# A change to a kernel

A Trainium2 kernel in raw Bass. Each change is traced through the code before it is run; then its result is given, and at the end why.

## The inputs

From the reference program:

~~~python
kernel_name = 'mk_gnn_resnorm_d4_gnn_r32_b39a66'
~~~

The reference program's inputs, by name, type and shape:

~~~text
x: float32 [3125, 256]
src: int32 [53125]
dst: int32 [53125]
edge_attr_8: float32 [53125, 8]
edge_weight: float32 [53125]
L0_gnn_W: float32 [4, 64, 256]
L0_gnn_attn: float32 [4, 128]
L1_gnn_W_in: float32 [256, 256]
L1_gnn_b_in: float32 [256]
L1_gnn_W1: float32 [3, 256, 256]
L1_gnn_b1: float32 [3, 256]
L1_gnn_g1: float32 [3, 256]
L1_gnn_be1: float32 [3, 256]
L1_gnn_W2: float32 [3, 256, 256]
L1_gnn_b2: float32 [3, 256]
L1_gnn_g_out: float32 [3, 256]
L1_gnn_b_out: float32 [3, 256]
L2_gnn_W: float32 [256, 256]
L2_gnn_b: float32 [256]
L3_gnn_W: float32 [256, 256]
L3_gnn_b: float32 [256]
~~~

## The kernel

This version passes the check below. Parts that the changes do not touch are left out, as marked.

~~~python
import concourse.bass as bass
from concourse import mybir
from contextlib import ExitStack, contextmanager
F32 = mybir.dt.float32
I32 = mybir.dt.int32
BF16 = mybir.dt.bfloat16
U32 = mybir.dt.uint32
ALU = mybir.AluOpType
ACT = mybir.ActivationFunctionType
AX = mybir.AxisListType
P = 128
N = 3125
E = 53125
D = 256
H, OUT = 4, 64
LAYERS = 3
KC = D // P
# ... lines 18 to 23 left out
RING = 4
BPC = 4
BPI = RING * BPC
GROUP = 2 * P
SHIFT = GROUP.bit_length() - 1
BPG = GROUP // P
GPC = BPC // BPG
GPI = RING * GPC
# ... lines 32 to 37 left out
HW = OUT + 1
HZ = H * HW
AW = HZ + 1
PARTS = 3
ZW = AW + PARTS * H // 2
LROWS = P * EC + GROUP
AWAY = -1.0e6
NEG = -2.0 ** 100
SLOPE = 0.01
# ... lines 47 to 53 left out
AHEAD = 3
# ... lines 55 to 61 left out
class Chain:
    def __init__(self, engine, sem):
        self.engine, self.sem, self.n = engine, sem, 0
# ... lines 65 to 67 left out
    def wait(self):
        self.engine.wait_ge(self.sem, self.n)
    def step(self, instruction):
        self(instruction)
        self.wait()
def build(nc, A):
# ... lines 74 to 87 left out
    with ExitStack() as outer:
        def sb(name, shape, dt=F32, where=outer):
            return where.enter_context(nc.sbuf_tensor(name, shape, dt))
# ... lines 91 to 93 left out
        iota = sb("iota", [P, P])
# ... lines 95 to 149 left out
        before = sb("before", [P, P], F32, pre)
# ... lines 151 to 189 left out
        def positions(last, ahead, sizes, pos):
# ... lines 191 to 200 left out
            last.wait()
            last.step(nc.vector.tensor_copy(pos[:, :], pos_f[:, :]))
        def count_tiles(last, counts):
# ... lines 204 to 206 left out
            last.wait()
        with ExitStack() as ps, stage(
            "s_cleared", "s_edges", "s_const", "s_pool", "s_chain", "s_dve", "s_pe", "s_x", "s_attr",
        ) as ((s_cleared, s_edges, s_const, s_pool, s_chain, s_dve, s_pe, s_x, s_attr), block):
# ... lines 211 to 213 left out
            def _(sp):
                def load(name, to, first):
                    sp.dma_start(to[0:EFULL, :], A[name][first:EFULL * EC + first].rearrange("(p c) -> p c", c=EC)).then_inc(s_edges, 16)
                    sp.dma_start(to[EFULL:EFULL + 1, 0:ETAIL - first],
                                 A[name][EFULL * EC + first:E].rearrange("(p c) -> p c", p=1)).then_inc(s_edges, 16)
# ... lines 219 to 232 left out
            def _(pool):
                nc.gpsimd.memset(ident[:, :], 0.0).then_inc(s_pool, 1)
                nc.gpsimd.memset(before[:, :], 1.0).then_inc(s_pool, 1)
# ... lines 236 to 293 left out
        with ExitStack() as ps, stage("s_chain", "s_staged", "s_scat0", "s_scat1", "s_seen", "s_dve", "s_pe", "s_copied") as (
                (s_chain, s_staged, s_scat0, s_scat1, s_seen, s_dve, s_pe, s_copied), block):
            s_scat = (s_scat0, s_scat1)
            sums2 = ps.enter_context(nc.psum_tensor("sums2", [P, 2, 32], F32))
            rec_stage = sb("rec_stage", [P, 2, SU, REC], F32, ps)
            pos_stage = sb("pos_stage", [P, 2, SU], U32, ps)
            pos_dst = sb("pos_dst", [P, EC], U32, ps)
# ... lines 301 to 310 left out
            def _(dve):
                with dve.If(is_unordered(dve)):
# ... lines 313 to 316 left out
                    def copy(col, h):
                        nc.vector.tensor_scalar(rec_stage[:, h, :, :], rec_dst[:, bass.ds(col, SU), :], 1.0, None, ALU.mult).then_inc(s_staged, 1)
                        nc.vector.tensor_scalar(pos_stage[:, h, :], pos_dst[:, bass.ds(col, SU)], 1.0, None, ALU.mult).then_inc(s_staged, 1)
# ... lines 320 to 326 left out
            def _(pe):
                with pe.If(is_unordered(pe)):
                    pe.wait_ge(s_dve, 1)
                    nc.tensor.matmul(sums2[:, 0, 0:NT + 1], before[:, :], count_dst[:, :], start=True, stop=True)
                    nc.tensor.matmul(sums2[:, 1, 0:NT + 1], every[:, :], count_dst[:, :], start=True, stop=True).then_inc(s_pe, 1)
            @block.gpsimd
            def _(pool):
                with pool.If(is_unordered(pool)):
                    with pool.Fori(0, SITER) as it:
                        for h in range(2):
                            pool.wait_ge(s_staged, it * 4 + 2 * h + 2)
                            pool.sem_inc(s_seen, 1)
                            for j in range(SU):
                                pool.indirect_dma_start(list_dst_d, bass.IndirectOffsetOnAxis(ap=pos_stage[:, h, j:j + 1], axis=0),
# ... lines 341 to 343 left out
        def load_by_dst(engine, first, count, s_rows):
            with engine.Fori(0, count // 4) as i:
                for j in range(4):
                    g = i * 4 + (first + j)
                    row = engine.value_load(row_by_dst[0:1, bass.ds(g, 1)], min_val=0, max_val=E)
                    engine.dma_start(list_dst[:, bass.ds(g * BPG, BPG), :],
                                     list_dst_d[bass.ds(row, GROUP), :].rearrange("(p b) w -> p b w", p=P)).then_inc(s_rows, 16)
        def layer_norm(dve, last, act_sem, sqrt_sem):
            for t in range(NT):
                last(nc.vector.bn_stats(stats[:, t, :], x[:, t, :]))
            last.wait()
            for t in range(NT):
                last(nc.vector.bn_aggr(meanvar[:, t, :], stats[:, t, :]))
            last.wait()
# ... lines 358 to 360 left out
            for t in range(NT):
                last(nc.vector.tensor_scalar(x[:, t, :], x[:, t, :], meanvar[:, t, 0:1], rstd[:, t:t + 1],
                                             ALU.subtract, ALU.mult))
            last.wait()
        def to_feature_major(source, s_out):
            with ExitStack() as ps, stage("s_turned", "s_copied") as ((s_turned, s_copied), block):
                turned = [ps.enter_context(nc.psum_tensor(f"turned{i}_{s_out}", [P, 4 * P], F32)) for i in range(4)]
                units = [(k, t, min(4, NT - t)) for t in range(0, NT, 4) for k in range(KC)]
                @block.tensor
                def _(pe):
                    for n, (k, t0, nt) in enumerate(units):
                        if n >= 4:
                            pe.wait_ge(s_copied, n - 3)
                        for t in range(nt):
                            last = nc.tensor.transpose(turned[n % 4][:, t * P:(t + 1) * P],
# ... lines 376 to 378 left out
                def _(act):
                    for n, (k, t0, nt) in enumerate(units):
                        act.wait_ge(s_turned, n + 1)
                        nc.scalar.activation(xT[:, k, t0 * P:(t0 + nt) * P], turned[n % 4][:, 0:nt * P],
                                             ACT.Copy).then_inc(s_copied, 1)
        def project(tag, loads, width, finish, table, table_width):
            with ExitStack() as ps, stage("s_w", "s_prod", "s_fin", "s_stored") as ((s_w, s_prod, s_fin, s_stored), block):
                prod = [ps.enter_context(nc.psum_tensor(f"prod{i}_{tag}", [P, 512], F32)) for i in range(4)]
# ... lines 387 to 413 left out
        def aggregate(tag, edges, tile_of_group, weighted):
            BANKS = 8
            with ExitStack() as ps, stage("s_index", "s_seen", "s_gath0", "s_gath1", "s_gath2", "s_gath3", "s_select",
                                          "s_sum", "s_added") as (
                    (s_index, s_seen, *s_gath, s_select, s_sum, s_added), block):
                total = [ps.enter_context(nc.psum_tensor(f"total{i}_{tag}", [P, 512], F32)) for i in range(BANKS)]
                @block.scalar
                def _(act):
                    with act.Fori(0, ITER) as it:
                        for r in range(RING):
                            act.wait_ge(s_sum, it * GPI + (r + 1) * GPC)
                            nc.scalar.activation(slot_node[:, r, 0:BPC], edges[:, bass.ds(it * BPI + r * BPC, BPC), 0],
                                                 ACT.Copy).then_inc(s_index, 1)
                @block.gpsimd
                def _(pool):
                    with pool.Fori(0, ITER) as it:
                        for r in range(RING):
                            pool.wait_ge(s_index, it * RING + (r + 1))
                            pool.sem_inc(s_seen, 1)
                            for j in range(BPC):
                                pool.indirect_dma_start(gathered[:, r, j, 0:D], None, node_d,
                                                        bass.IndirectOffsetOnAxis(ap=slot_node[:, r, j:j + 1], axis=0)
                                                        ).then_inc(s_gath[r], 16)
                @block.tensor
                def _(pe):
                    pe.sem_inc(s_sum, GPI)
                    with pe.Fori(0, ITER) as it:
                        for r in range(RING):
                            pe.wait_ge(s_gath[r], it * (16 * BPC) + 16 * BPC)
                            pe.wait_ge(s_select, it * BPI + (r + 1) * BPC)
                            for g in range(r * GPC, (r + 1) * GPC):
                                pe.wait_ge(s_added, it * GPI + (g + 1 + GPI - BANKS))
                                for b in range(BPG):
                                    j = (g - r * GPC) * BPG + b
                                    last = nc.tensor.matmul(total[g % BANKS][:, 0:D], select[:, r, j, :], gathered[:, r, j, 0:D],
                                                            start=b == 0, stop=b == BPG - 1)
                                last.then_inc(s_sum, 1)
                @block.vector
                def _(dve):
                    def one_hots(it, r):
                        dve.wait_ge(s_sum, it * GPI + (r + 1) * GPC)
                        for j in range(BPC):
                            at = edges[:, bass.ds(it * BPI + (r * BPC + j), 1), :]
                            if weighted:
                                one = nc.vector.tensor_scalar(select[:, r, j, :], iota[:, :], at[:, 0, 1:2], at[:, 0, 2:3],
                                                              ALU.is_equal, ALU.mult)
                            else:
                                one = nc.vector.tensor_scalar(select[:, r, j, :], iota[:, :], at[:, 0, 1:2], None, ALU.is_equal)
                            one.then_inc(s_select, 1)
                    def add(it, r):
                        for g in range(r * GPC, (r + 1) * GPC):
                            group = it * GPI + g
                            t = dve.value_load(tile_of_group[0:1, bass.ds(group, 1)], min_val=0, max_val=TRASH)
                            dve.wait_ge(s_sum, group + (GPI + 1))
                            dve.wait_ge(s_added, group + GPI)
                            nc.vector.tensor_tensor(acc[:, bass.ds(t, 1), 0:D], total[g % BANKS][:, 0:D],
                                                    acc[:, bass.ds(t, 1), 0:D], ALU.add).then_inc(s_added, 1)
                    dve.sem_inc(s_added, GPI)
                    with dve.Fori(0, ITER) as it:
                        for r in range(RING):
                            one_hots(it, r)
                            if r:
                                add(it, r - 1)
                        add(it, RING - 1)
        first_table(nc, A, stage, locals())
        pre.close()
        gathered = sb("gathered", [P, RING, BPC, ZW])
        select = sb("select", [P, RING, BPC, P])
# ... lines 482 to 486 left out
        def h0_rows(t, prod):
            if t is None:
                return acc
            return nc.vector.tensor_tensor(acc[:, t, 0:D], prod[:, 0:D], brow[:, :], ALU.add)
# ... lines 491 to 510 left out
        def rows4(t, prod):
            if t is None:
                return acc
            return nc.vector.tensor_scalar(acc[:, t, 0:D], prod[:, 0:D], dinv[:, t:t + 1], None, ALU.mult)
# ... lines 515 to 523 left out
def residual_norm(nc, stage, v, tag, acc, how):
    x, brow, dinv, rstd, meanvar, eps, big = (v[n] for n in ("x", "brow", "dinv", "rstd", "meanvar", "eps", "big"))
    A = v["A"]
    with stage("s_chain", "s_bias", "s_var", "s_std", "s_pre", "s_tanh") as ((s_chain, s_bias, s_var, s_std, s_pre, s_tanh), block):
# ... lines 528 to 547 left out
        def _(dve):
# ... lines 549 to 551 left out
            if how is None:
                last.step(nc.vector.tensor_tensor(x[:, :, :], x[:, :, :], acc[:, 0:NT, 0:D], ALU.add))
            if how == "unit":
                for t in range(NT):
                    last(nc.vector.tensor_tensor(acc[:, t, 0:D], acc[:, t, 0:D], brow[:, :], ALU.add))
                last.wait()
                for t in range(NT):
                    last(nc.vector.tensor_scalar(acc[:, t, 0:D], acc[:, t, 0:D], 0.0, None, ALU.max))
                last.wait()
                last.step(nc.vector.tensor_tensor(big[:, 0:NT, 0:D], acc[:, 0:NT, 0:D], acc[:, 0:NT, 0:D], ALU.mult))
# ... lines 562 to 566 left out
                for t in range(NT):
                    last(nc.vector.scalar_tensor_tensor(x[:, t, :], acc[:, t, 0:D], rstd[:, t:t + 1], x[:, t, :],
                                                        ALU.mult, ALU.add))
                last.wait()
                dve.sem_inc(s_tanh, 1)
            if how == "tanh":
                for t in range(NT):
                    last(nc.vector.scalar_tensor_tensor(acc[:, t, 0:D], acc[:, t, 0:D], dinv[:, t:t + 1], brow[:, :],
                                                        ALU.mult, ALU.add))
                    last.wait()
                    dve.sem_inc(s_pre, 1)
                for t in range(NT):
                    dve.wait_ge(s_tanh, t + 1)
                    last(nc.vector.scalar_tensor_tensor(x[:, t, :], acc[:, t, 0:D], v["zero_mean"][:, 0:1], x[:, t, :],
                                                        ALU.add, ALU.add))
                last.wait()
            v["layer_norm"](dve, last, s_var, s_std)
def layer_mlp(nc, A, stage, v):
# ... lines 585 to 587 left out
    with ExitStack() as own:
        bstats = sb(f"bstats{l}", [P, KC, len(CHUNKS), 6], F32, own)
        bmv = sb(f"bmv{l}", [P, KC, 2], F32, own)
        scale = sb(f"bscale{l}", [P, KC], F32, own)
# ... lines 592 to 594 left out
        for m, (src, dst) in enumerate(((xT, hT), (hT, xT))):
            with ExitStack() as ps, stage("s_w", "s_prod", "s_out", "s_stat", "s_std", "s_chain", "s_coef", "s_vec") as (
                    (s_w, s_prod, s_out, s_stat, s_std, s_chain, s_coef, s_vec), block):
                prod = [ps.enter_context(nc.psum_tensor(f"mlp{l}{m}{i}", [P, NCOL], F32)) for i in range(4)]
# ... lines 599 to 618 left out
                def _(act):
                    act.wait_ge(s_vec, 16 * 3 * KC)
                    for u, (c, n, f) in enumerate(units):
                        act.wait_ge(s_prod, u + 1)
                        nc.scalar.activation(dst[:, f, c:c + n], prod[u % 4][:, 0:n], ACT.Identity,
                                             bias=column[:, 3 * m, f:f + 1]).then_inc(s_out, 1)
                    act.wait_ge(s_stat, 1)
                    nc.scalar.activation(scale[:, :], bmv[:, :, 1], ACT.Sqrt, bias=v["eps"][:, 0:1]).then_inc(s_std, 1)
                    act.wait_ge(s_coef, 1)
                    for f in range(KC):
                        nc.scalar.activation(dst[:, f, :], dst[:, f, :], ACT.Relu, bias=shift[:, f:f + 1], scale=scale[:, f:f + 1])
                @block.vector
                def _(dve):
# ... lines 632 to 637 left out
                    last.wait()
                    for f in range(KC):
                        last(nc.vector.bn_aggr(bmv[:, f, :], bstats[:, f, :, :]))
                    last.wait()
                    dve.sem_inc(s_stat, 1)
                    dve.wait_ge(s_std, 1)
                    last.step(nc.vector.reciprocal(scale[:, :], scale[:, :]))
                    last.step(nc.vector.tensor_tensor(scale[:, :], scale[:, :], column[:, 3 * m + 1, :], ALU.mult))
                    last.step(nc.vector.tensor_tensor(shift[:, :], bmv[:, :, 0], scale[:, :], ALU.mult))
                    last.step(nc.vector.tensor_tensor(shift[:, :], column[:, 3 * m + 2, :], shift[:, :], ALU.subtract))
                    dve.sem_inc(s_coef, 1)
        with ExitStack() as ps, stage("s_turned", "s_copied", "s_stored") as ((s_turned, s_copied, s_stored), block):
            turned = [ps.enter_context(nc.psum_tensor(f"back{l}{i}", [P, 2, D], F32)) for i in range(4)]
            units = [(t, min(2, NT - t)) for t in range(0, NT, 2)]
            @block.tensor
            def _(pe):
                for n, (t0, nt) in enumerate(units):
                    if n >= 4:
                        pe.wait_ge(s_copied, n - 3)
                    for t in range(nt):
                        for k in range(KC):
                            last = nc.tensor.transpose(turned[n % 4][:, t, k * P:(k + 1) * P],
# ... lines 660 to 662 left out
            def _(act):
                for n, (t0, nt) in enumerate(units):
                    act.wait_ge(s_turned, n + 1)
                    nc.scalar.activation(acc[:, t0:t0 + nt, 0:D], turned[n % 4][:, 0:nt, :], ACT.Copy).then_inc(s_copied, 1)
# ... lines 667 to 673 left out
def first_table(nc, A, stage, v):
    sb, rows, z_d, xT, big, acc, w_sb, w2_sb, dst_score, pos_src = (
        v[n] for n in ("sb", "rows", "z_d", "xT", "big", "acc", "w_sb", "w2_sb", "dst_score", "pos_src"))
    with ExitStack() as ps, ExitStack() as small, stage(
            "s_zero", "s_load", "s_prod", "s_weights", "s_row", "s_ready", "s_stored", "s_rows", "s_chain", "s_dve",
            "s_pe", "s_parts") as (
            (s_zero, s_load, s_prod, s_weights, s_row, s_ready, s_stored, s_rows, s_chain, s_dve, s_pe, s_parts), block):
        a_diag = sb("a_diag", [P, KC, 2 * H], F32, small)
        rest = sb("rest", [P, NT, H], F32, small)
        score_w = ps.enter_context(nc.psum_tensor("score_w", [P, KC, 2 * H], F32))
        prod = [ps.enter_context(nc.psum_tensor(f"z_prod{i}", [P, 512], F32)) for i in range(3)]
        sums = ps.enter_context(nc.psum_tensor("sums3", [P, 2, 32], F32))
        totals = ps.enter_context(nc.psum_tensor("totals", [P, 8], F32))
        wide = [ps.enter_context(nc.psum_tensor(f"wide_b{i}", [P, 512], F32)) for i in range(2)]
        heads = w_sb[:, :, 0:HZ].rearrange("p k (h o) -> p k h o", h=H)
        parts = big[:, :, AW:ZW].bitcast(BF16)
        scores = big[:, :, 0:HZ].rearrange("p t (h o) -> p t h o", h=H)[:, :, :, OUT]
        @block.sync
        def _(sp):
# ... lines 693 to 695 left out
            for h in range(H):
                at = (h * OUT) % P
                for side in range(2):
                    c = side * H + h
                    sp.dma_start(a_diag[at:at + OUT, h * OUT // P, c:c + 1],
                                 A["L0_gnn_attn"][0, side * OUT:(side + 1) * OUT].rearrange("(p a) -> p a", a=1)).then_inc(s_load, 16)
            for k in range(KC):
                sp.dma_start(xT[:, k, 0:N], A["xT"][k * P:(k + 1) * P, :]).then_inc(s_load, 16)
                sp.dma_start(heads[:, k, :, 0:OUT],
# ... lines 705 to 711 left out
        def _(pool):
            nc.gpsimd.memset(a_diag[:, :, :], 0.0).then_inc(s_zero, 1)
            nc.gpsimd.memset(xT[:, :, N:NPAD], 0.0).then_inc(s_zero, 1)
            nc.gpsimd.memset(big[:, :, HZ:AW], 1.0).then_inc(s_zero, 1)
# ... lines 716 to 718 left out
        def _(pe):
# ... lines 720 to 726 left out
            for t in range(NT):
                if t >= 3:
                    pe.wait_ge(s_row, t - 2)
                for k in range(KC):
                    last = nc.tensor.matmul(prod[t % 3][:, 0:HZ + H], xT[:, k, t * P:(t + 1) * P], w_sb[:, k, :],
# ... lines 732 to 734 left out
            nc.tensor.matmul(sums[:, 0, 0:NT + 1], v["before"][:, :], v["count_src"][:, :], start=True, stop=True)
# ... lines 736 to 739 left out
        def _(act):
            act.wait_ge(s_prod, 1)
            nc.scalar.activation(heads[:, :, :, OUT], score_w[:, :, 0:H], ACT.Copy)
            nc.scalar.activation(w_sb[:, :, HZ:HZ + H], score_w[:, :, H:2 * H], ACT.Copy).then_inc(s_weights, 1)
            for t in range(NT):
                act.wait_ge(s_prod, t + 2)
                nc.scalar.activation(dst_score[:, t, :], prod[t % 3][:, HZ:HZ + H], ACT.Copy)
                nc.scalar.activation(big[:, t, 0:HZ], prod[t % 3][:, 0:HZ], ACT.Copy).then_inc(s_row, 1)
            v["load_by_dst"](act, 0, GROUPS // 2, s_rows)
        @block.vector
        def _(dve):
            last = Chain(dve, s_chain)
            v["tile_numbers"](last, v["key_src"], v["tile_f"])
            last(nc.vector.scalar_tensor_tensor(v["rec_src"][:, :, 1], v["tile_f"][:, :], -float(P), v["rec_src"][:, :, 1],
                                                ALU.mult, ALU.add))
            v["count_tiles"](last, v["count_src"])
            dve.wait_ge(s_row, NT)
            first = scores
            for i in range(PARTS):
                to = parts[:, :, i * H:(i + 1) * H]
                last.step(nc.vector.tensor_copy(to, first))
                if i < PARTS - 1:
                    last.step(nc.vector.tensor_tensor(rest[:, :, :], first, to, ALU.subtract))
                    first = rest[:, :, :]
# ... lines 764 to 767 left out
            last.step(nc.vector.tensor_scalar(sizes_i[:, :], sums[:, 1, 0:NT + 1], float(GROUP - 1), None, ALU.add))
            last.step(nc.vector.tensor_scalar(sizes_i[:, :], sizes_i[:, :], SHIFT, None, ALU.logical_shift_right))
            last.step(nc.vector.tensor_scalar(sizes[:, :], sizes_i[:, :], float(GROUP), None, ALU.mult))
# ... lines 771 to 774 left out
            last.step(nc.vector.scalar_tensor_tensor(pos_src[:, :], slot_p[:, :], float(BLOCKS + SPARE), slot_b[:, :],
                                                     ALU.mult, ALU.add))
            v["tables"](last, step, v["tile_by_src"], totals[0:NT, 0:1], totals[0:NT, 1:2], wide)
            dve.wait_ge(s_rows, 16 * GROUPS)
            at = v["list_dst"][:, :, 1].rearrange("p (g b) -> p g b", b=BPG)
            last.step(nc.vector.tensor_tensor(at, at, v["key_by_dst"][:, :].rearrange("p (g b) -> p g b", b=1).broadcast_to(
                [P, GROUPS, BPG]), ALU.subtract))
def attention(nc, A, stage, v):
    sb, z_d, x, acc, ident, iota, gathered, select, slot_node, dst_score = (
        v[n] for n in ("sb", "z_d", "x", "acc", "ident", "iota", "gathered",
                       "select", "slot_node", "dst_score"))
    edges, dinv, rec_src, pos_src = v["list_dst"], v["dinv"], v["rec_src"], v["pos_src"]
    tile_of_group = v["tile_by_dst"]
    with ExitStack() as own:
        node_state = sb("node_state", [P, NT + 1, 2 * H], F32, own)
        raise_to = sb("raise_to", [P, 2 * H], F32, own)
        pick = sb("pick", [P, H, P], BF16, own)
        ident4 = sb("ident4", [P, H, P], BF16, own)
        ident_b = sb("ident_b", [P, P], BF16, own)
        pick_col = sb("pick_col", [P, H], F32, own)
        miss = sb("miss", [P, 4, GROUP], BF16, own)
        select_t = sb("select_t", [P, 2, GROUP], F32, own)
        one = sb("one", [P, 1], F32, own)
        neg = sb("neg", [P, 1], F32, own)
        score_t = sb("score_t", [P, 2, GROUP], BF16, own)
        block_top = sb("block_top", [P, H], F32, own)
        node_side = sb("node_side", [P, 2 * H], F32, own)
        raised = sb("raised", [P, H], F32, own)
        keep = sb("keep", [P, 4, H], F32, own)
        logit = sb("logit", [P, 2, BPG, H], F32, own)
        logit2 = sb("logit2", [P, BPG, H], F32, own)
        rec_stage = sb("rec_stage_src", [P, 2, SB, REC], F32, own)
        pos_stage = sb("pos_stage_src", [P, 2, SB], U32, own)
        with stage("s_init") as ((s_init,), block):
            @block.vector
            def _(dve):
                last = Chain(dve, s_init)
                nc.vector.tensor_copy(node_state[:, :, 0:H], dst_score[:, :, :])
                nc.vector.memset(node_state[:, :, H:2 * H], NEG * SLOPE)
                nc.vector.memset(raise_to[:, :], NEG)
                nc.vector.memset(score_t[:, :, :], 0.0)
                nc.vector.memset(one[:, :], 1.0)
                nc.vector.memset(neg[:, :], NEG)
                nc.vector.tensor_copy(ident_b[:, :], ident[:, :])
                nc.vector.tensor_copy(ident4[:, :, :], ident[:, :].rearrange("p (a m) -> p a m", a=1).broadcast_to([P, H, P]))
                last.step(nc.vector.tensor_tensor(pick_col[:, :], ident[:, 0:H], ident[:, H:2 * H], ALU.add))
                last.step(nc.vector.tensor_tensor(pick_col[:, :], pick_col[:, :], ident[:, 2 * H:3 * H], ALU.add))
                last.step(nc.vector.tensor_copy(pick[:, :, :], pick_col[:, :].rearrange("p (h m) -> p h m", m=1).broadcast_to([P, H, P])))
        names = ("s_index", "s_seen", "s_gath0", "s_gath1", "s_gath2", "s_gath3", "s_hot", "s_miss", "s_turned", "s_score_t",
                 "s_miss_t", "s_masked_t", "s_chain", "s_top", "s_nodes", "s_keep", "s_select_t", "s_side", "s_logit", "s_exp", "s_row",
                 "s_sum", "s_scaled", "s_added", "s_stage0", "s_stage1", "s_scat0", "s_scat1")
        with ExitStack() as ps, stage(*names) as (
                (s_index, s_seen, s_gath0, s_gath1, s_gath2, s_gath3, s_hot, s_miss, s_turned, s_score_t,
                 s_miss_t, s_masked_t, s_chain, s_top, s_nodes, s_keep, s_select_t, s_side, s_logit, s_exp, s_row,
                 s_sum, s_scaled, s_added, s_stage0, s_stage1, s_scat0, s_scat1), block):
            s_gath, s_stage, s_scat = (s_gath0, s_gath1, s_gath2, s_gath3), (s_stage0, s_stage1), (s_scat0, s_scat1)
# ... lines 831 to 837 stand in the diff
                    engine.wait_ge(sem, value)
            def place_of(g):
                g = g % GPI
                return g // GPC, (g % GPC) * BPG
            def turns(engine, body):
                body(0, first=True, last=False)
                with engine.Fori(1, ITER - 1) as it:
                    body(it, first=False, last=False)
                body(ITER - 1, first=False, last=True)
            @block.sync
            def _(sp):
                def load(i, h):
                    col = i * (2 * SB) + h * SB
                    sp.dma_start(rec_stage[:, h, :, :], rec_src[:, bass.ds(col, SB), :]).then_inc(s_stage[h], 16)
                    sp.dma_start(pos_stage[:, h, :], pos_src[:, bass.ds(col, SB)]).then_inc(s_stage[h], 16)
                for h in range(2):
                    load(0, h)
                with sp.Fori(1, SPAIRS) as i:
                    for h in range(2):
                        sp.wait_ge(s_scat[h], i * (16 * SB))
                        load(i, h)
            @block.gpsimd
            def _(pool):
                def turn(it, h, pair):
                    for r in range(RING):
                        pool.wait_ge(s_index, it * RING + (r + 1))
                        pool.sem_inc(s_seen, 1)
                        for j in range(BPC):
                            pool.indirect_dma_start(gathered[:, r, j, 0:ZW], None, z_d,
                                                    bass.IndirectOffsetOnAxis(ap=slot_node[:, r, j:j + 1], axis=0)
                                                    ).then_inc(s_gath[r], 16)
                        if pair is not None:
                            if r == 0:
                                pool.wait_ge(s_stage[h], pair * 32 + 32)
                                pool.sem_inc(s_seen, 1)
                            for j in range(r * SG, (r + 1) * SG):
                                pool.indirect_dma_start(
                                    v["list_src_d"], bass.IndirectOffsetOnAxis(ap=pos_stage[:, h, j:j + 1], axis=0),
                                    rec_stage[:, h, j, :], None).then_inc(s_scat[h], 16)
                turn(0, 0, None)
                with pool.Fori(0, SPAIRS) as pair:
                    for h in range(2):
                        turn(pair * 2 + (h + 1), h, pair)
                for it in range(2 * SPAIRS + 1, ITER):
                    turn(it, 0, None)
                for h in range(2):
                    pool.wait_ge(s_scat[h], 16 * SB * SPAIRS)
            @block.scalar
            def _(act):
                def index(it, r):
                    nc.scalar.activation(slot_node[:, r, :], edges[:, bass.ds(it * BPI + r * BPC, BPC), 0],
                                         ACT.Copy).then_inc(s_index, 1)
                def copy_scores(it, g):
                    n = it * GPI + g
                    act.wait_ge(s_turned, n + 1)
                    wait(act, s_masked_t, n - 1)
                    nc.scalar.activation(score_t[0:PARTS * H, g % 2, :], turned[0:PARTS * H, 0:GROUP], ACT.Copy).then_inc(s_score_t, 1)
                def make_miss(it, g):
                    n = it * GPI + g
                    r, b0 = place_of(g)
                    act.wait_ge(s_hot, n + 1)
                    wait(act, s_masked_t, n - 3)
                    nc.scalar.activation(miss[:, g % 4, :].rearrange("p (b m) -> p b m", m=P), select[:, r, b0:b0 + BPG, :], ACT.Identity,
                                         scale=-NEG, bias=neg[:, 0:1]).then_inc(s_miss, 1)
                def copy_miss(it, g):
                    n = it * GPI + g
                    act.wait_ge(s_miss_t, n + 1)
# ... lines 905 to 929 stand in the diff
                            if not (last and ahead):
                                wait(act, s_sum, n - 1)
# ... lines 932 to 943 stand in the diff
                def turn_miss(it, g):
                    n = it * GPI + g
                    r, b0 = place_of(g)
                    pe.wait_ge(s_miss, n + 1)
                    wait(pe, s_select_t, n)
                    for b in range(BPG):
                        ins = nc.tensor.transpose(miss_t[:, b * P:(b + 1) * P], miss[:, g % 4, b * P:(b + 1) * P], ident_b[:, :])
                    ins.then_inc(s_miss_t, 1)
                def turn_scores(it, g):
                    n = it * GPI + g
                    r, b0 = place_of(g)
                    pe.wait_ge(s_gath[r], (it + g // GPI) * (16 * BPC) + 16 * BPC)
                    wait(pe, s_score_t, n)
                    for b in range(BPG):
                        ins = nc.tensor.transpose(turned[0:PARTS * H, b * P:(b + 1) * P],
                                                  gathered[:, r, b0 + b, AW:ZW].bitcast(BF16), ident_b[:, :])
                    ins.then_inc(s_turned, 1)
                def sum_rows(n, g):
                    r, b0 = place_of(g)
                    pe.wait_ge(s_row, n + 1)
                    pe.wait_ge(s_hot, n + 1)
                    wait(pe, s_added, n - 1)
                    for b in range(BPG):
                        ins = nc.tensor.matmul(total[g % 2][:, 0:AW], select[:, r, b0 + b, :],
                                               gathered[:, r, b0 + b, 0:AW], start=b == 0, stop=b == BPG - 1)
                    ins.then_inc(s_sum, 1)
                def spread(it, g):
                    n = it * GPI + g
                    pe.wait_ge(s_score_t, n + 1)
                    wait(pe, s_top, n)
                    for b in range(BPG):
                        nc.tensor.matmul(masked_t[:, b, :, :], miss[:, g % 4, b * P:(b + 1) * P], ident4[:, :, :],
                                         start=True, stop=False)
                        for q in range(H):
                            ins = nc.tensor.matmul(masked_t[:, b, q, :], pick[:, q, :], score_t[:, g % 2, b * P:(b + 1) * P],
                                                   start=False, stop=q == H - 1)
                    ins.then_inc(s_masked_t, 1)
# ... lines 981 to 1073 stand in the diff
                (s_chain, s_deg, s_root, s_var, s_std, s_rows), block):
            @block.sync
            def _(sp):
                sp.dma_start(v["list_src"][:, :, :], v["list_src_d"].rearrange("(p b) w -> p b w", p=P)[:, 0:BLOCKS, :]).then_inc(s_rows, 16)
                sp.wait_ge(s_rows, 16)
            @block.scalar
            def _(act):
                act.wait_ge(s_deg, 1)
                nc.scalar.activation(dinv[:, :], dinv[:, :], ACT.Sqrt).then_inc(s_root, 1)
                act.wait_ge(s_var, 1)
                nc.scalar.activation(v["rstd"][:, :], v["meanvar"][:, :, 1], ACT.Sqrt, bias=v["eps"][:, 0:1]).then_inc(s_std, 1)
            @block.vector
            def _(dve):
                last = Chain(dve, s_chain)
                last.step(nc.vector.tensor_scalar(dinv[:, :], acc[:, 0:NT, HZ], 1.0, None, ALU.add))
                dve.sem_inc(s_deg, 1)
                sums = acc[:, 0:NT, 0:HZ].rearrange("p t (q o) -> p t q o", q=H)
                last.step(nc.vector.tensor_scalar(rden[:, :, :], sums[:, :, :, OUT], DEN_EPS, None, ALU.max))
                last.step(nc.vector.reciprocal(rden[:, :, :], rden[:, :, :]))
                for q in range(H):
                    last(nc.vector.tensor_tensor(sums[:, :, q, 0:OUT], sums[:, :, q, 0:OUT],
                                                 rden[:, :, q:q + 1].broadcast_to([P, NT, OUT]), ALU.mult))
                last.wait()
                for q in range(H):
                    last(nc.vector.tensor_tensor(x[:, :, q * OUT:(q + 1) * OUT], x[:, :, q * OUT:(q + 1) * OUT],
                                                 sums[:, :, q, 0:OUT], ALU.add))
                last.wait()
# ... lines 1101 to 1106 left out
def kernel(**inputs):
# ... lines 1108 to 1112 left out
    laid["W_rows"] = _np.ascontiguousarray(_np.asarray(inputs["L0_gnn_W"]).reshape(H * OUT, D))
# ... lines 1114 to 1123 left out
~~~

## The check

Each version is built for the chip and then run in the instruction-level simulator with its race detector on. The run must end, and the outputs must be finite and agree with the reference within bounds. A version can fail by a data race, a semaphore race, a deadlock, NaN or inf, wrong values, a read of memory that it has not written, or a refusal by the build. The simulator fills memory that was never written with NaN and refuses most reads of bytes that still belong to an earlier tile. The race detector takes semaphore waits and drains, with what follows from them, as order. Queue order serves between TensorE's matmuls and transposes, except in the row-tile case below; on another engine it does not order a compute instruction's write after an earlier compute instruction's read, whatever the distance. It also counts as data races, when nothing orders them, two engines on one PSUM bank and 32-partition quadrant, reads included; two matmuls from different row tiles of one tiling mode into one bank and quadrant; and two Pool instructions in which different Q7 cores both read or both write the same 16 partitions, the cores being counted from each operand's start partition. A wait on an engine's compute instruction covers its earlier compute instructions. Most reads of SBUF or PSUM bytes last written under another tensor's name are refused, padding included.

## Change 1, to the kernel above

~~~diff
--- before.py
+++ after.py
@@ -831,7 +831,7 @@
             masked_t = ps.enter_context(nc.psum_tensor("masked_t", [P, BPG, H, P], F32))
             miss_t = ps.enter_context(nc.psum_tensor("miss_t", [P, 2 * 512], BF16))
             turned = ps.enter_context(nc.psum_tensor("turned", [P, 2 * 512], BF16))
-            side = ps.enter_context(nc.psum_tensor("side", [P, BPG, 2 * H], F32))
+            side = [ps.enter_context(nc.psum_tensor(f"side{i}", [P, BPG, 2 * H], F32)) for i in range(2)]
             total = [ps.enter_context(nc.psum_tensor(f"total{i}", [P, 512], F32)) for i in range(2)]
             def wait(engine, sem, value):
                 if not isinstance(value, int) or value > 0:
@@ -905,25 +905,29 @@
                     wait(act, s_side, n - 1)
                     nc.scalar.activation(select_t[:, g % 2, :], miss_t[:, 0:GROUP], ACT.Identity, scale=-1.0 / NEG,
                                          bias=one[:, 0:1]).then_inc(s_select_t, 1)
+                def weigh(n, g):
+                    r, b0 = place_of(g)
+                    act.wait_ge(s_logit, n + 1)
+                    slot_rows = gathered[:, r, b0:b0 + BPG, 0:HZ].rearrange("p b (q o) -> p b q o", q=H)
+                    nc.scalar.activation(slot_rows[:, :, :, OUT], logit[:, g % 2, :, :], ACT.Exp).then_inc(s_exp, 1)
+                    act.wait_ge(s_exp, n + 1)
+                    for b in range(BPG):
+                        for q in range(H):
+                            ins = nc.scalar.activation(slot_rows[:, b, q, 0:OUT], slot_rows[:, b, q, 0:OUT], ACT.Identity,
+                                                       scale=slot_rows[:, b, q, OUT:HW])
+                    ins.then_inc(s_row, 1)
                 def body(it, first, last):
                     for g in range(GPI):
                         n = it * GPI + g
-                        r, b0 = place_of(g)
+                        if not (last and g >= GPI - 2):
+                            copy_scores(it, g + 2)
                         if not (last and g == GPI - 1):
-                            copy_scores(it, g + 1)
                             copy_miss(it, g + 1)
                         act.wait_ge(s_nodes, n + 1)
                         wait(act, s_added, n - 3)
                         nc.scalar.activation(keep[:, g % 4, :], raised[:, :], ACT.Exp).then_inc(s_keep, 1)
-                        act.wait_ge(s_logit, n + 1)
-                        slot_rows = gathered[:, r, b0:b0 + BPG, 0:HZ].rearrange("p b (q o) -> p b q o", q=H)
-                        nc.scalar.activation(slot_rows[:, :, :, OUT], logit[:, g % 2, :, :], ACT.Exp).then_inc(s_exp, 1)
-                        act.wait_ge(s_exp, n + 1)
-                        for b in range(BPG):
-                            for q in range(H):
-                                ins = nc.scalar.activation(slot_rows[:, b, q, 0:OUT], slot_rows[:, b, q, 0:OUT], ACT.Identity,
-                                                           scale=slot_rows[:, b, q, OUT:HW])
-                        ins.then_inc(s_row, 1)
+                        if not (first and g == 0):
+                            weigh(n - 1, (g - 1) % GPI)
                         if g % GPC == 1:
                             c = (g // GPC - 1) % RING
                             ahead = 1 if g > 1 else 0
@@ -932,12 +936,15 @@
                                 index(it + ahead, c)
                         if not (last and g >= GPI - AHEAD):
                             make_miss(it, g + AHEAD)
+                    if last:
+                        weigh(n, GPI - 1)
                 for r in range(RING - 1):
                     index(0, r)
                 for g in range(AHEAD):
                     make_miss(0, g)
                 copy_scores(0, 0)
                 copy_miss(0, 0)
+                copy_scores(0, 1)
                 turns(act, body)
             @block.tensor
             def _(pe):
@@ -981,93 +988,107 @@
                 def body(it, first, last):
                     for g in range(GPI):
                         n = it * GPI + g
-                        r, b0 = place_of(g)
-                        end = last and g == GPI - 1
-                        if not end:
-                            turn_scores(it, g + 1)
-                            turn_miss(it, g + 1)
+                        if not (last and g == GPI - 1):
                             spread(it, g + 1)
+                        if not (first and g < 2):
+                            sum_rows(n - 2, (g - 2) % GPI)
+                        if not (last and g >= GPI - 2):
+                            turn_scores(it, g + 2)
+                            turn_miss(it, g + 2)
                         pe.wait_ge(s_select_t, n + 1)
                         pe.wait_ge(s_nodes, n + 1)
-                        wait(pe, s_logit, n)
+                        wait(pe, s_logit, n - 1)
                         for b in range(BPG):
-                            ins = nc.tensor.matmul(side[:, b, :], select_t[:, g % 2, b * P:(b + 1) * P], node_side[:, :],
+                            ins = nc.tensor.matmul(side[g % 2][:, b, :], select_t[:, g % 2, b * P:(b + 1) * P], node_side[:, :],
                                                    start=True, stop=True)
                         ins.then_inc(s_side, 1)
-                        if not (first and g == 0):
-                            sum_rows(n - 1, (g - 1) % GPI)
                     if last:
-                        sum_rows(n, GPI - 1)
-                turn_scores(0, 0)
-                turn_miss(0, 0)
+                        for back in (1, 0):
+                            sum_rows(n - back, GPI - 1 - back)
+                for g in range(2):
+                    turn_scores(0, g)
+                    turn_miss(0, g)
                 spread(0, 0)
                 turns(pe, body)
             @block.vector
             def _(dve):
-                LINKS = 7
-                def one_hots(it, g):
+                NODE_LINKS, SLOT_LINKS = 4, 3
+                def one_hot(it, g, b):
                     n = it * GPI + g
                     r, b0 = place_of(g)
                     wait(dve, s_sum, n - (GPI - 1))
-                    for b in range(BPG):
-                        at = edges[:, bass.ds(n * BPG + b, 1), 1]
-                        ins = nc.vector.tensor_scalar(select[:, r, b0 + b, :], iota[:, :], at, None, ALU.is_equal)
-                    ins.then_inc(s_hot, 1)
-                def add(n, g, t):
+                    ins = nc.vector.tensor_scalar(select[:, r, b0 + b, :], iota[:, :], edges[:, bass.ds(n * BPG + b, 1), 1],
+                                                  None, ALU.is_equal)
+                    if b == BPG - 1:
+                        ins.then_inc(s_hot, 1)
+                def rescale(n, g, t):
                     dve.wait_ge(s_keep, n + 1)
                     wait(dve, s_added, n)
                     sums = acc[:, bass.ds(t, 1), 0:HZ].rearrange("p a (q o) -> p (a q) o", q=H)
                     nc.vector.tensor_tensor(sums, sums,
                                             keep[:, g % 4, :].rearrange("p (q a) -> p q a", a=1).broadcast_to([P, H, HW]),
                                             ALU.mult).then_inc(s_scaled, 1)
+                def add(n, g, t):
                     dve.wait_ge(s_scaled, n + 1)
                     dve.wait_ge(s_sum, n + 1)
                     nc.vector.tensor_tensor(acc[:, bass.ds(t, 1), :], total[g % 2][:, 0:AW], acc[:, bass.ds(t, 1), :],
                                             ALU.add).then_inc(s_added, 1)
                 def tile_of(n):
                     return dve.value_load(tile_of_group[0:1, bass.ds(n, 1)], min_val=0, max_val=TRASH)
+                def logits(n, g, link):
+                    r, b0 = place_of(g)
+                    dve.wait_ge(s_side, n + 1)
+                    scores = gathered[:, r, b0:b0 + BPG, 0:HZ].rearrange("p b (q o) -> p b q o", q=H)
+                    link(nc.vector.tensor_tensor(logit2[:, :, :], scores[:, :, :, OUT], side[g % 2][:, :, 0:H], ALU.add))
+                    link(nc.vector.scalar_tensor_tensor(logit2[:, :, :], logit2[:, :, :], SLOPE, logit2[:, :, :],
+                                                        ALU.mult, ALU.max))
+                    link(nc.vector.tensor_tensor(logit2[:, :, :], logit2[:, :, :], side[g % 2][:, :, H:2 * H], ALU.subtract))
+                    nc.vector.tensor_scalar(logit[:, g % 2, :, :], logit2[:, :, :], 0.0, None, ALU.min).then_inc(s_logit, 1)
                 def body(it, first, last):
-                    before = [] if first else [tile_of(it * GPI - 2), tile_of(it * GPI - 1)]
+                    before = [] if first else [tile_of(it * GPI - back) for back in (3, 2, 1)]
                     for g in range(GPI):
                         n = it * GPI + g
-                        r, b0 = place_of(g)
-                        c = [n * LINKS]
-                        def link(ins):
+                        c = [0 if first and g == 0 else n * (NODE_LINKS + SLOT_LINKS) - SLOT_LINKS]
+                        def link(ins, between=None):
                             ins.then_inc(s_chain, 1)
                             c[0] = c[0] + 1
+                            if between:
+                                between()
                             dve.wait_ge(s_chain, c[0])
+                        old = not (first and g < 3)
+                        ahead = not (last and g >= GPI - AHEAD)
                         t = tile_of(n)
                         dve.wait_ge(s_masked_t, n + 1)
                         nc.vector.tensor_reduce(block_top[:, :], masked_t[:, :, :, :].rearrange("p b q e -> p q b e"),
                                                 AX.XY, ALU.max).then_inc(s_top, 1)
+                        if ahead:
+                            one_hot(it, g + AHEAD, 0)
                         dve.wait_ge(s_top, n + 1)
                         state = node_state[:, bass.ds(t, 1), :]
-                        link(nc.vector.tensor_tensor(block_top[:, :], block_top[:, :], state[:, 0, 0:H], ALU.add))
+                        link(nc.vector.tensor_tensor(block_top[:, :], block_top[:, :], state[:, 0, 0:H], ALU.add),
+                             (lambda: one_hot(it, g + AHEAD, 1)) if ahead else None)
                         link(nc.vector.scalar_tensor_tensor(raise_to[:, H:2 * H], block_top[:, :], SLOPE, block_top[:, :],
-                                                            ALU.mult, ALU.max))
+                                                            ALU.mult, ALU.max),
+                             (lambda: rescale(n - 3, (g - 3) % GPI, before[0])) if old else None)
                         wait(dve, s_side, n)
-                        ins = nc.vector.tensor_tensor(node_side[:, :], state[:, 0, :], raise_to[:, :], ALU.max)
-                        link(ins)
+                        link(nc.vector.tensor_tensor(node_side[:, :], state[:, 0, :], raise_to[:, :], ALU.max))
                         wait(dve, s_keep, n)
                         link(nc.vector.tensor_tensor(raised[:, :], state[:, 0, H:2 * H], node_side[:, H:2 * H], ALU.subtract))
                         nc.vector.tensor_scalar(state[:, 0, H:2 * H], node_side[:, H:2 * H], 1.0, None, ALU.mult).then_inc(s_nodes, 1)
-                        if not (first and g < 2):
-                            add(n - 2, (g - 2) % GPI, before.pop(0))
+                        if old:
+                            add(n - 3, (g - 3) % GPI, before.pop(0))
                         before.append(t)
-                        if not (last and g >= GPI - AHEAD):
-                            one_hots(it, g + AHEAD)
-                        dve.wait_ge(s_side, n + 1)
-                        scores = gathered[:, r, b0:b0 + BPG, 0:HZ].rearrange("p b (q o) -> p b q o", q=H)
-                        link(nc.vector.tensor_tensor(logit2[:, :, :], scores[:, :, :, OUT], side[:, :, 0:H], ALU.add))
-                        link(nc.vector.scalar_tensor_tensor(logit2[:, :, :], logit2[:, :, :], SLOPE, logit2[:, :, :],
-                                                            ALU.mult, ALU.max))
-                        link(nc.vector.tensor_tensor(logit2[:, :, :], logit2[:, :, :], side[:, :, H:2 * H], ALU.subtract))
-                        nc.vector.tensor_scalar(logit[:, g % 2, :, :], logit2[:, :, :], 0.0, None, ALU.min).then_inc(s_logit, 1)
+                        if not (first and g == 0):
+                            logits(n - 1, (g - 1) % GPI, link)
                     if last:
-                        for back in (1, 0):
+                        dve.wait_ge(s_logit, n)
+                        logits(n, GPI - 1, link)
+                        for back in (2, 1, 0):
+                            rescale(n - back, GPI - 1 - back, before[0])
                             add(n - back, GPI - 1 - back, before.pop(0))
                 for g in range(AHEAD):
-                    one_hots(0, g)
+                    for b in range(BPG):
+                        one_hot(0, g, b)
                 turns(dve, body)
         rden = sb("rden", [P, NT, H], F32, own)
         with stage("s_chain", "s_deg", "s_root", "s_var", "s_std", "s_rows") as (
~~~

### Trace

1. The hunks, with GPI = 8, GPC = 2, BPG = 2, AHEAD = 3, n = it·8 + g, and N groups in all.
- PSUM: `side` becomes two tensors, `side[g % 2]`.
- ScalarE: the weighting moves into `weigh`, run for n−1. `copy_scores` runs two groups ahead (`s_turned`, `s_masked_t`, `score_t`).
- ScalarE ends: tail `weigh(n, GPI - 1)`, prologue `copy_scores(0, 1)`.
- TensorE body: `spread(n+1)`, `sum_rows(n-2)`, both turns for n+2, then `side` under `s_logit >= n-1`. Prologue and tail are longer.
- VectorE: `one_hot` per block, `rescale` and `add` for n−3, `logits` for n−1, new `s_chain` base, tail wait on `s_logit`.

2. Does PSUM hold it? `masked_t` is 2·4·128·4 = 4096 B, two banks. `miss_t` and `turned` take one each, the totals two. The two 64 B `side` tensors, at a bank each, bring the sum to 8 banks, 16384 B of 16384 B.
TensorE writes `side[n % 2]` while VectorE may still read `side[(n-1) % 2]`, and nothing orders them. The Trainium skill, "PSUM — Partial Sum Buffer", states that two engines collide on one bank and quadrant even at different addresses. The allocator is not printed. The diff declares two separate tensors, and one bank each fits exactly. No printed line puts them in one bank, so this stays a risk and not a finding.

3. Chain counts. Body 0 starts at 0 and makes 4 links. Body 1 starts at 7 − 3 = 4 and makes 4 + 3, ending at 11, which equals 14 − 3 for body 2. Body 8 starts at 53 = 4 + 7·7. The tail `logits` continues the last `c`. Instructions run by `between` increment `s_hot` and `s_scaled` only, so the counts agree.

4. Prologue. TensorE `turn_scores(0, 1)` needs `s_score_t >= 1`. `turn_miss(0, 1)` needs `s_miss >= 2` and `s_select_t >= 1`. ScalarE gives these by `make_miss` 0..2, which need only VectorE's prologue `one_hot` calls (`s_hot`), and by `copy_scores(0, 0)` and `copy_miss(0, 0)`, which need only group 0's turns. `copy_scores(0, 1)` needs `s_turned >= 2`, and its `s_masked_t` wait is 0 and is skipped. Each wait is met.

5. Is there a cycle in a middle trip, n = 10?
- TensorE `spread(11)`: `s_score_t >= 12` (ScalarE body 9), `s_top >= 11` (VectorE body 10, after `spread(10)`).
- `sum_rows(8)`: `s_row >= 9` (`weigh(8)`, ScalarE body 9, after `logits(8)` in VectorE body 9), `s_added >= 7` (`add(6)`, VectorE body 9).
- `turn_scores(12)`: ring 2, indexed in ScalarE body 7 (g = 7, c = 2, ahead = 1) under `s_sum >= 6`, from TensorE body 7.
- `turn_miss(12)`: `s_miss >= 13` (end of ScalarE body 9) and `s_select_t >= 12`. The latter is `copy_miss(11)` in ScalarE body 10, behind `copy_scores(12)`, which needs `s_turned >= 13`. `turn_scores(12)` stands ahead of `turn_miss(12)`, so it is supplied.
- VectorE body 10: `s_side >= 10` (TensorE body 9), `s_keep >= 10` (ScalarE body 9), `add(7)` needs `s_sum >= 8` (TensorE body 9), `one_hot(13)` needs `s_sum >= 6`.
- ScalarE body 11: `index` waits `s_sum >= 10`, that is `sum_rows(9)` in TensorE body 11, which needs `weigh(9)` from ScalarE body 10.
Every wait points to an earlier producer.

6. Tail, n = N−1. `weigh(N-1)` needs `logits(N-1)`, which needs `s_side >= N` and comes before the tail adds. `add(N-3)` needs `s_sum >= N-2`, from TensorE body N−1. `sum_rows(N-1)` needs `s_added >= N-2`, which that add gives. The guards leave N turns, N copies and N spreads. The run ends.

7. Buffers reused between TensorE and ScalarE.
- `score_t[m % 2]`: `wait(act, s_masked_t, n - 1)` covers `spread(m-2)`, its last reader.
- `select_t`: `wait(act, s_side, n - 1)` covers the `side` matmuls of m−2.
- `turned` and `miss_t`: the waits on `s_score_t` and `s_select_t` at value m cover the copy of m−1, so the banks alternate strictly.
- `miss[m % 4]`: `s_masked_t >= m-3` covers `spread(m-4)` and the earlier `turn_miss(m-4)`.
- `spread(n+1)` has no `s_miss` wait of its own, yet `turn_miss(n+1)` waited `s_miss >= n+2` one body earlier, or in the prologue for groups 0 and 1.

8. `side[n % 2]` is rewritten after `wait(pe, s_logit, n - 1)`, the last instruction of `logits(n-2)`. It is read after `dve.wait_ge(s_side, n + 1)`. Both directions are guarded.

9. Can `logits(m)` overwrite `logit[m % 2]` before the Exp of `weigh(m-2)` reads it? In a body, `logits(m)` follows `s_keep >= m+1`, and keep(m) follows `weigh(m-2)` on ScalarE. In the tail, `logits(N-1)` follows only `s_keep >= N-1`, and keep(N−2) stands before `weigh(N-3)`, so that line does not cover it. However, `logits(N-1)` waits `s_side >= N`. That matmul follows `sum_rows(N-3)`, which waited `s_row >= N-2`, the end of `weigh(N-3)`. The order holds through TensorE.

10. Neighbours on VectorE.
- `logit2` is read by the closing `min` and rewritten a body later, with waits on later VectorE instructions between. In the tail, `dve.wait_ge(s_logit, n)` covers `logits(N-2)`.
- `state` is written with `s_nodes` and read after the next `s_top` wait.
- `node_side` is rewritten after `s_side >= n` and two links, `raised` after `s_keep >= n`.
- `acc`: `rescale(m)` waits `s_added >= m`, and `add(m)` waits `s_scaled >= m+1`.
- The old `one_hots` wait on `s_sum` and the `s_side` wait both survive in the new functions.

11. `keep[n % 4]` is rewritten under `s_added >= n-3`, that is `add(n-4)`, which waited on `rescale(n-4)`, the reader. `total[m % 2]` is rewritten under `s_added >= m-1`. While `add(7)` reads `total1`, `sum_rows(8)` writes `total0`, another bank.

12. The `gathered` ring. At g = 3, c = 0 and `s_sum >= n-1` covers groups n−3 and n−2, the occupants of ring 0. Their reads in `logits` and writes in `weigh` precede `s_row` and so the sum. Each `s_gath` wait is a full 64 per turn, with the next gather held behind that sum. `select` of group m is rewritten under `s_sum >= m-7`, after `sum_rows(m-8)`.

13. Values and operands. `before` holds tiles n−3, n−2, n−1 at each old step. On the first turn it fills over g = 0..2 and gives tile 0 at g = 3, and the tail pops N−3..N−1. Per group the order is still rescale by keep(m), then add, with logits taken against group m's maximum. Each `logits` instruction has at most one PSUM input. One more `value_load` is live, and the register budget is not printed.

14. Weighing. No printed wait is unmet, no count disagrees, and each reused buffer has a closing line. The riskiest new ordered access is the tail write of `logit` in step 9, closed by `dve.wait_ge(s_side, n + 1)` behind `pe.wait_ge(s_row, n + 1)`. The remaining doubt is the bank placement of the two `side` tensors, which would show as a data race. The version is expected to pass.

Verdict before the run: it passes the check (chance of passing: 80 in 100).

### Result

The version passed the check.

## Why change 1 passed

A near version failed with a data race:

~~~text
PsumBankConflict: PSUM bank conflict (core 0): Activation READ(turned) and the earlier PE WRITE(turned) both use PSUM bank 3, partitions 0-31, and nothing orders them: the earlier instruction is PE instruction #72 and engine Activation is only synchronized with PE instructions through #68.
Prior Instruction I-2561 :  PE Matmult out=[dt.bfloat16@turned_set+384:[[512, 12], [1, 128]]] in=[dt.bfloat16@ident_b_set:[[128, 128], [1, 128]], dt.bfloat16@gathered_set+2124:[[8544, 128], [1, 12]]] start_tensor_calc=True stop_tensor_calc=True is_transpose=True tile_size=(128, 32) tile_position=(0, 0)  update:S[s_turned_5]++1
[cut]
~~~

From that version to this one (the hunks that bear on the fault; 6 others are left out):

~~~diff
--- before.py
+++ after.py
@@ -830,7 +830,7 @@
             s_gath, s_stage, s_scat = (s_gath0, s_gath1, s_gath2, s_gath3), (s_stage0, s_stage1), (s_scat0, s_scat1)
             masked_t = ps.enter_context(nc.psum_tensor("masked_t", [P, BPG, H, P], F32))
-            miss_t = ps.enter_context(nc.psum_tensor("miss_t", [P, 2, GROUP], BF16))
-            turned = ps.enter_context(nc.psum_tensor("turned", [P, 2, GROUP], BF16))
-            side = ps.enter_context(nc.psum_tensor("side", [P, 2, BPG, 2 * H], F32))
+            miss_t = ps.enter_context(nc.psum_tensor("miss_t", [P, 2 * 512], BF16))
+            turned = ps.enter_context(nc.psum_tensor("turned", [P, 2 * 512], BF16))
+            side = [ps.enter_context(nc.psum_tensor(f"side{i}", [P, BPG, 2 * H], F32)) for i in range(2)]
             total = [ps.enter_context(nc.psum_tensor(f"total{i}", [P, 512], F32)) for i in range(2)]
             def wait(engine, sem, value):
@@ -892,5 +892,5 @@
                     act.wait_ge(s_turned, n + 1)
                     wait(act, s_masked_t, n - 1)
-                    nc.scalar.activation(score_t[0:PARTS * H, g % 2, :], turned[0:PARTS * H, g % 2, :], ACT.Copy).then_inc(s_score_t, 1)
+                    nc.scalar.activation(score_t[0:PARTS * H, g % 2, :], turned[0:PARTS * H, 0:GROUP], ACT.Copy).then_inc(s_score_t, 1)
                 def make_miss(it, g):
                     n = it * GPI + g
@@ -961,7 +961,7 @@
                     r, b0 = place_of(g)
                     pe.wait_ge(s_gath[r], (it + g // GPI) * (16 * BPC) + 16 * BPC)
-                    wait(pe, s_score_t, n - 1)
+                    wait(pe, s_score_t, n)
                     for b in range(BPG):
-                        ins = nc.tensor.transpose(turned[0:PARTS * H, g % 2, b * P:(b + 1) * P],
+                        ins = nc.tensor.transpose(turned[0:PARTS * H, b * P:(b + 1) * P],
                                                   gathered[:, r, b0 + b, AW:ZW].bitcast(BF16), ident_b[:, :])
                     ins.then_inc(s_turned, 1)
~~~

The change lets TensorE run a group ahead of the readers of its PSUM outputs, so it could most easily break on a shared bank. The Trainium skill, "PSUM — Partial Sum Buffer", states that two engines on one bank and 32-partition quadrant collide even at different addresses.

The near version split `turned` as `[P, 2, GROUP]` bf16, 1024 B in one bank, and loosened the wait to `wait(pe, s_score_t, n - 1)`. For group 1 that value is 0 and the wait is skipped. ScalarE's `copy_scores(0, 0)` waits only `s_turned >= 1`. The message names "Activation READ(turned)" against I-2561 in bank 3, whose offset 384 = 256 + 128 is the second block of the second half; its input offset 2124 = 3·534 + 522 is block 3 of ring 0, so g = 1.

This version keeps one region and `wait(pe, s_score_t, n)`: the transposes of group n start after the copy of group n−1, and `act.wait_ge(s_turned, n + 1)` holds the copy behind them. These lines stand unchanged from the kernel before the change; what the change adds is the turns for g + 2 and the prologue order that meets the wait.

`side`, which is not serialised that way, is double-buffered as two tensors. The near version held both halves in a single `side` tensor, which would likely conflict too, but the printed message names only `turned`. Behaviour on a chip: not run.

The trace in hindsight. The forecast was right. Step 7 decided it: the waits on `s_score_t` and `s_select_t` at value n keep TensorE and ScalarE apart on `turned` and `miss_t`, and step 4 showed the prologue meets them. 

Step 2 rested on unprinted allocation, assuming one bank for each `side` tensor; the sum 2 + 1 + 1 + 2 + 2 = 8 banks holds. The pass settles that doubt for the race detector, and the build settles the register doubt of step 13. Step 14 named the tail write of `logit` as riskiest, whereas the near version's fault lay in the `turned` bank.

To carry over. When a pipeline is deepened so that TensorE writes a PSUM buffer for the next group while another engine reads the last one, check order by bank and quadrant: either the two buffers lie in different banks or different quadrants, or the writer waits for the read of the group just before. Halves of one small tensor share a bank.
